# A change to a kernel

A Trainium2 kernel in raw Bass. Each change is traced through the code before it is run; then its result is given, and at the end why.

## The inputs

From the reference program:

~~~python
kernel_name = 'mk_gnn_preln_d4_gnn_r32_9aa2c1'
~~~

The reference program's inputs, by name, type and shape:

~~~text
x: float32 [3125, 256]
src: int32 [50000]
dst: int32 [50000]
edge_attr_5: float32 [50000, 5]
edge_weight: float32 [50000]
L0_gnn_edge_rep: float32 [6250, 256]
L0_gnn_W1: float32 [512, 256]
L0_gnn_g1: float32 [256]
L0_gnn_b1: float32 [256]
L0_gnn_W2a: float32 [256, 512]
L0_gnn_g2a: float32 [512]
L0_gnn_b2a: float32 [512]
L0_gnn_W2b: float32 [512, 256]
L0_gnn_g2b: float32 [256]
L0_gnn_b2b: float32 [256]
L0_gnn_epsilon: float32 []
L1_gnn_lin0_w: float32 [256, 256]
L1_gnn_lin0_b: float32 [256]
L1_gnn_conv_w: float32 [3, 256, 256]
L2_gnn_weight: float32 [256, 256]
L2_gnn_attn_l: float32 [4, 64]
L2_gnn_attn_r: float32 [4, 64]
L3_gnn_W1: float32 [256, 256]
L3_gnn_b1: float32 [256]
L3_gnn_W2: float32 [256, 256]
L3_gnn_b2: float32 [256]
L3_gnn_wa1: float32 [256]
L3_gnn_ba1: float32 [1]
L3_gnn_wa2: float32 [256]
L3_gnn_ba2: float32 [1]
~~~

## The kernel

This version passes the check below. Parts that the changes do not touch are left out, as marked.

~~~python
from contextlib import ExitStack
import concourse.bass as bass
from concourse import mybir
ALU = mybir.AluOpType
ACT = mybir.ActivationFunctionType
F32 = mybir.dt.float32
F32R = mybir.dt.float32r
BF16 = mybir.dt.bfloat16
F16 = mybir.dt.float16
U8 = mybir.dt.uint8
I32 = mybir.dt.int32
AX_X = mybir.AxisListType.X
P = 128
N = 3125
E = 50000
H = 256
NT = -(-N // P)
NP = NT * P
LAST = N - (NT - 1) * P
BLK = 448
NB = -(-N // BLK)
LD = NB * BLK
JH = H // P
NG = 7
NCH = 392
GRP = NCH // NG
NE = -(-E // P)
ROWS_E = E // P
LAST_E = E - ROWS_E * P
NBAT = NCH // 8
KS = 416
NPASS = KS // 8
KQ = KS // 2
PAT = 17152
assert GRP * NG == NCH and NBAT * 8 == NCH and NPASS * 8 == KS and (NCH * P + NT * (P - 1)) // P <= KS
BN_EPS = 1e-5
SPARE = NP * LD
TINY = 1e-20
HEADS = 4
OC = H // HEADS
# ... lines 41 to 44 left out
RING = 6
# ... lines 46 to 53 left out
LG = 5
# ... lines 55 to 59 left out
FRONT_BANKS = (0, 4, 5, 6, 7)
SORT_G = EARLY + -(-NBAT // 3)
LEFT = (GRP - SORT_G) * NG
# ... lines 63 to 74 stand in the diff
assert MID_W == PAIR_0 * 2 * NG and GRP % 2 == 0
class Signal:
    def __init__(self, sem):
        self.sem, self.n, self.extra = sem, 0, 0
    def on(self, ins, by=1):
        ins.then_inc(self.sem, by)
        self.n += by
        return self.n + self.extra
def wait(eng, sem, value):
    if isinstance(value, int) and value <= 0:
        return
    eng.wait_ge(sem, value)
# ... lines 87 to 130 left out
def gnn_kernel(nc, x, src, dst, edge_weight, edge_rep, W1, g1, b1, W2a, g2a, b2a, W2b, g2b, b2b,
# ... lines 132 to 145 left out
    with ExitStack() as ctx:
        def sb(name, shape, dt=F32):
            return ctx.enter_context(nc.sbuf_tensor(name, shape, dt))
        def sem(name):
            return ctx.enter_context(nc.semaphore(name))
# ... lines 151 to 157 stand in the diff
        tab_x = nc.dram_tensor("tab_x", (NP, XE), F32).ap()
        tab_l = nc.dram_tensor("tab_l", (NP, HEADS), F32).ap()
        counts_rows = counts[0:SPARE].rearrange("(r c) o -> r (c o)", c=LD)
        weights_rows = weights[0:SPARE].rearrange("(r c) o -> r (c o)", c=LD)
        W_ = NT * H
        reg_at = -(-nc.sbuf_base // 32) * 32
        reg = sb("reg", [P, 6 * W_])
        def rounded(name, at, n):
            return nc.alloc_sbuf_tensor_at(name, [P, n], F32R, offset=reg_at + 4 * at)
        def typed(name, at, n, dt):
            return nc.alloc_sbuf_tensor_at(name, [P, n], dt, offset=at)
        def view(at, *dims):
            n = 1
            for d in dims:
                n *= d
            v = reg[:, at:at + n]
            if len(dims) == 1:
                return v
            if len(dims) == 2:
                return v.rearrange("p (a b) -> p a b", a=dims[0])
            return v.rearrange("p (a b c) -> p a b c", a=dims[0], b=dims[1])
        RA, RB, RC, RD, RE, RF = (k * W_ for k in range(6))
        x_nat = view(RA, NT, H)
        g_nat = view(RB, NT, H)
# ... lines 182 to 186 left out
        zeros = ring_t[:, 0:BLK]
# ... lines 188 to 209 left out
        en, en_odd = view(RD, NT, H), view(RB, NT, H)
        F0 = RE
        unit_at = F0
        unit_hot = [typed(f"unit_hot{k}", reg_at + 4 * unit_at + 2 * k * 8 * P, 8 * P, BF16) for k in range(2)]
        at = F0 + 8 * P
        hot_s = [typed(f"hot_s{k}", reg_at + 4 * at + 2 * k * BLK, KS, BF16) for k in range(8)]; at += 4 * BLK
        hot_l = [typed(f"hot_l{k}", reg_at + 4 * at + 4 * k * P, 2 * P, BF16) for k in range(8)]; at += 8 * P
        lane, slot = view(at, NCH), view(at + NCH, NCH); at += 2 * NCH
        int_a, int_b = view(at, NCH).bitcast(I32), view(at + NCH, NCH).bitcast(I32); at += 2 * NCH
        mean_row = view(at, H); at += H
# ... lines 220 to 243 stand in the diff
        rows_at = (tuple(RF + DR + k * UW for k in range(ROWS)),) * 4 + (
            (RF + LD, RF + LD + UW, RD + ROWS * UW, RD + (ROWS + 1) * UW),)
        assert DR + ROWS * UW <= W_ and LD + 2 * UW <= W_ and (ROWS + 2) * UW <= W_
        supT, x0T, dinv_row = view(RD, JH, NP), view(RE, JH, NP), view(RF, DR)
        gT2 = view(RF, JH, NP)
        xt_nat, xt_edge = view(RD, NT, XW), view(RD + NT * XW, NT, XE)
# ... lines 250 to 275 left out
        t_hi, t_nlo, t_w, t_cell, t_c, t_wc, vals_c, pay1 = [table(k) for k in range(8)]
        dist = [dist0, pay1[:, 0:P]]
        cw4 = typed("cw4", wts_at + 4 * 8 * NCH, 4 * NCH, BF16)[:, :].rearrange("p (c f) -> p c f", f=4)
        assert 10 * NCH <= CONV
        ix_w = wts[:, CONV:CONV + NCH].bitcast(I32)
        vals_w = wts[:, CONV + NCH:CONV + 2 * NCH]
        ix_c = wts[:, CONV + 2 * NCH:CONV + 3 * NCH].bitcast(I32)
# ... lines 283 to 288 stand in the diff
        after_p = sb("after_p", [P, P])
        steps = sb("steps", [P, KS], F16)
        absg, nb_row = sb("absg", [P, H]), sb("nb_row", [P, H])
        tile_ix = sb("tile_ix", [P, KS], I32)
        consts = sb("consts", [P, 16])
        my_row, spare, k_col, t_col, neg_a = (
            consts[:, 0:1], consts[:, 1:1 + NG], consts[:, 8:12], consts[:, 12:16], sb("neg_a", [P, JH]))
# ... lines 296 to 304 left out
        sc = sb("sc", [P, 4, NT])
        dinv = sb("dinv", [P, NT])
        a2 = sb("a2", [P, NT])
        epsc = sb("epsc", [P, 4])
        i_src, i_dst = base_i, tot[:, :].bitcast(I32)
        el = sb("el", [P, NT, HEADS])
        al = sb("al", [P, NT, HEADS])
        am = sb("am", [P, 2, NT])
        cnt = am[:, 1, :]
# ... lines 314 to 322 stand in the diff
        memset_done, consts_ready, raw_ready, x_loaded, er_loaded, w_loaded, w1_loaded = names(
            "memset_done", "consts_ready", "raw_ready", "x_loaded", "er_loaded", "w_loaded", "w1_loaded")
        g_loaded, w1_signed, zeroed_c, zeroed_w, conv_loaded = names(
            "g_loaded", "w1_signed", "zeroed_c", "zeroed_w", "conv_loaded")
# ... lines 327 to 329 left out
        centred, tables_stored, cells_ready_cp, cells_stored, raw_cvt = names(
            "centred", "tables_stored", "cells_ready_cp", "cells_stored", "raw_cvt")
        totals_ready, scanned, tables_ready = names("totals_ready", "scanned", "tables_ready")
        hot_ready, sorted_n, low_ready, dist_ready, hw_ready, deg_done = names(
# ... lines 334 to 336 left out
        pair_loaded = [sem(f"pair_loaded{k}") for k in range(2)]
        pair_tested, pair_tot, pair_ready = names("pair_tested", "pair_tot", "pair_ready")
        r_loaded = [sem(f"r_loaded{k}") for k in range(2)]
        count_added, weight_added, pool_go = names("count_added", "weight_added", "pool_go")
        tile_col, tile_row, tile_ready = names("tile_col", "tile_row", "tile_ready")
        s_low_ready, s_ix_ready, low_T, low_copied, low_stored = names(
# ... lines 343 to 354 stand in the diff
        lhs_in, lhs_high, lhs_low = sem("lhs_in"), sem("lhs_high"), sem("lhs_low")
        bnn_var, bnn_std, bnn_scale, bnn_relu = sem("bnn_var"), sem("bnn_std"), sem("bnn_scale"), sem("bnn_relu")
        sup_tail = sem("sup_tail")
        gat_w_ready, xt_stored, gi_ready, gat_loaded, l_stored, x_plus = names(
            "gat_w_ready", "xt_stored", "gi_ready", "gat_loaded", "l_stored", "x_plus")
        edge_l = [sem(f"edge_l{s}") for s in range(NSPLIT)]
        edge_x = [sem(f"edge_x{s}") for s in range(NSPLIT)]
        gi_cleared = sem("gi_cleared")
        exp_in, exp_out = sem("exp_in"), sem("exp_out")
        late_rows, xi_ready, xj_ready, out_t, stored = names("late_rows", "xi_ready", "xj_ready", "out_t", "stored")
        tail0, x_added = sem("tail0"), sem("x_added")
        def nat(d, rows=NP):
            return d[0:(NT - 1) * P].rearrange("(t p) c -> p t c", p=P)
# ... lines 368 to 373 left out
        def bcast(v, n):
            return v.unsqueeze(2).to_broadcast([v.shape[0], v.shape[1], n])
        def empty_bank(eng, g, also=()):
            eng.wait_ge(filled, g + 1)
# ... lines 378 to 383 stand in the diff
        def unit(q):
            return q // PU, q % PU // GU, q % GU // 2, q % 2
# ... lines 386 to 395 left out
        def lhs_split(pi, part):
            return lhs_r[lhs_at[pi][part]][:, :].rearrange("p (t c) -> p t c", c=H)
# ... lines 398 to 403 left out
        def high_rows(q):
# ... lines 405 to 415 left out
            else:
                nc.scalar.activation(high, ring[q % RING][:, 0:w], ACT.Identity,
                                     scale=dinv[:, t:t + 1]).then_inc(rows_high, 1)
        def low_rows(q):
            pi, _, t, _ = unit(q)
            w = unit_width(q)
            rows, high, low = ring[q % RING][:, 0:w], rows_split(pi, q)[:, 0:w].bitcast(F32), low_part(q)[:, 0:w]
# ... lines 423 to 426 left out
            else:
                nc.vector.scalar_tensor_tensor(low, rows, dinv[:, t:t + 1], high, ALU.mult,
                                               ALU.subtract).then_inc(rows_low, 1)
# ... lines 430 to 438 left out
        def _(sp):
            sp.wait_ge(memset_done, 1)
            full = 3 * P * P
            for raw, dram in ((raw_dst, dst), (raw_src, src), (raw_w, edge_weight)):
                sp.dma_start(raw[:, 0:3, :], dram[0:full].rearrange("(b p e) -> p b e", p=P, e=P)).then_inc(raw_ready, 16)
                sp.dma_start(raw[0:ROWS_E - 3 * P, 3, :], dram[full:ROWS_E * P].rearrange("(p e) -> p e", e=P)).then_inc(raw_ready, 16)
# ... lines 445 to 455 stand in the diff
                    sp.dma_start(rows[t * P:(t + 1) * P].rearrange("r (a b) -> r a b", a=NB), wide).then_inc(zeroed, 16)
                sp.dma_start(flat[SPARE:SPARE + n * P].rearrange("(a p) o -> p (a o)", p=P), zeros[:, 0:n]).then_inc(zeroed, 16)
            sp.wait_ge(low_copied, 1)
            sp.dma_start(low_rows_d[0:3 * P].rearrange("(b p) e -> p b e", p=P),
                         low_sb[:, 0:3 * P].rearrange("p (b e) -> p b e", e=P)).then_inc(low_stored, 16)
            sp.dma_start(low_rows_d[3 * P:KS], low_sb[4 * P - KS:P, 3 * P:4 * P]).then_inc(low_stored, 16)
            sp.wait_ge(low_stored, 32)
            def load_cells(g):
                sp.wait_ge(same_ready, cells_free(g))
                k, _ = cells_slot(g)
                sp.dma_start(cells_b[k], cells[g * NG:(g + 1) * NG].rearrange("a e -> (a e)").unsqueeze(0).to_broadcast([P, NG * P])).then_inc(r_loaded[k], 16)
            def load_low(i):
                if i >= 2:
                    sp.wait_ge(oT_ready, i - 1)
                sp.dma_start(dr[i % 2][:, :], low_rows_d[8 * i:8 * i + 8].rearrange("a e -> (a e)").unsqueeze(0).to_broadcast([P, 8 * P])).then_inc(dr_loaded[i % 2], 16)
            def store_z(s):
# ... lines 472 to 478 stand in the diff
                if i + 2 < NPASS:
                    load_low(i + 2)
                store_z(2 * i)
                store_z(2 * i + 1)
                for q in range(4 * i, 4 * i + 4):
                    if TESTED.get(q, GRP) + 2 < GRP:
# ... lines 485 to 491 stand in the diff
                sp.dma_start(cells_b[i % 2], cells[g * NG:(g + 1) * NG].rearrange("a e -> (a e)").unsqueeze(0).to_broadcast([P, NG * P])).then_inc(pair_loaded[i % 2], 16)
            sp.wait_ge(same_ready, NG * GRP)
# ... lines 494 to 501 stand in the diff
            def load_unit(q):
                pi, gi, t, h = unit(q)
# ... lines 504 to 509 left out
            def stream(pi):
                if pi == 1:
                    sp.wait_ge(weight_added, 16 * NE)
# ... lines 513 to 560 left out
        def _(pool):
# ... lines 562 to 575 left out
            def add_count(k):
                if k % NG == 0:
                    pool.wait_ge(cells_ready, k // NG + 1)
                    wait(pool, count_added, 16 * k)
# ... lines 580 to 582 left out
            def add_weight(k):
                if k < MID_W and k % NG == 0:
                    pool.wait_ge(cells_ready, k // NG + 1)
                    wait(pool, weight_added, 16 * k)
# ... lines 587 to 590 left out
                    pool.sem_inc(pool_go, 1)
                pool.indirect_dma_start(weights, bass.IndirectOffsetOnAxis(ap=ix_w[:, k:k + 1], axis=0),
# ... lines 593 to 599 stand in the diff
            done_c = done_w = 0
            def add_counts(n):
                nonlocal done_c
                for k in range(done_c, min(NE, done_c + n)):
                    add_count(k)
                done_c = min(NE, done_c + n)
# ... lines 606 to 611 left out
            add_counts(W_FROM)
            pool.wait_ge(zeroed_w, 16 * (NT + 1))
            while done_c < C_FIRST:
                add_counts(NG)
# ... lines 616 to 626 stand in the diff
                add_counts(NG)
                add_weights(W_MID[k % len(W_MID)])
            assert done_w == MID_W
            add_weights(NE)
            pool.memset(i_src[:, :], N).then_inc(gi_cleared, 1)
            pool.memset(i_dst[:, :], N).then_inc(gi_cleared, 1)
            pool.wait_ge(gi_cleared, 2)
            full = (NT - 1) * P
            for ix, dram in ((i_src, src), (i_dst, dst)):
                pool.dma_start(ix[:, 0:NT - 1], dram[0:full].rearrange("(t p) -> p t", p=P)).then_inc(gi_ready, 16)
                pool.dma_start(ix[0:LAST, NT - 1:NT], dram[full:N].unsqueeze(1)).then_inc(gi_ready, 16)
            pool.wait_ge(gi_ready, 64)
            pool.wait_ge(l_stored, 16)
            for s in range(NSPLIT):
                for t in range(s * LG, (s + 1) * LG):
                    pool.indirect_dma_start(el[:, t, :], None, tab_l,
                                            bass.IndirectOffsetOnAxis(ap=i_src[:, t:t + 1], axis=0)).then_inc(edge_l[s], 16)
# ... lines 644 to 651 left out
        def _(act):
# ... lines 653 to 655 left out
            def layernorm(k, before=lambda q: None, stage=None, dest=None):
                def apply(q):
                    act.wait_ge(ln_scale, k * (NT // LG) + q + 1)
                    for t in range(q * LG, (q + 1) * LG):
                        act.activation(g_nat[:, t, :], x_nat[:, t, :], ACT.Relu, bias=sc[:, 3, t:t + 1],
                                       scale=sc[:, 2, t:t + 1]).then_inc(ln_out, 1)
# ... lines 662 to 707 left out
            def load_cells(g):
                wait(act, same_ready, cells_free(g))
                k, _ = cells_slot(g)
                act.dma_start(cells_b[k], cells[g * NG:(g + 1) * NG].rearrange("a e -> (a e)").unsqueeze(0).to_broadcast([P, NG * P])).then_inc(r_loaded[k], 16)
# ... lines 712 to 722 left out
            load_cells(2)
            copy_pairs("P", g_nat)
# ... lines 725 to 733 stand in the diff
                for c in range(8 * i, 8 * i + 8):
                    wait(act, sorted_n, c - 7)
                    h, u = hot_l[c % 8], unit_hot[i % 2][:, c % 8 * P:(c % 8 + 1) * P]
                    act.activation(h[:, 0:P], u, ACT.Copy, scale=pay1[:, c:c + 1])
                    act.activation(h[:, P:2 * P], u, ACT.Copy, scale=pay2[:, c:c + 1]).then_inc(lanes_ready, 1)
                if i % 3 == 0:
                    load_cells(EARLY + i // 3 + 2)
                if i == 30:
                    act.wait_ge(centred, 2)
                    act.wait_ge(tables_stored, 16 * 4)
# ... lines 744 to 759 stand in the diff
            def high_lhs(pi, s, dest, got):
                act.wait_ge(lhs_in, lhs_step(pi, s))
                act.activation(dest, got, ACT.Copy).then_inc(lhs_high, 1)
            def high_step(pi, s):
                ts = slice(s * LG, (s + 1) * LG)
                got = en if pi == 0 else view(lhs_at[pi][1], NT, H)
# ... lines 766 to 773 left out
            for stage, dest, nj in (("h2", h2T, 2 * JH), ("h3", h3T, JH)):
                if stage == "h3":
                    act.wait_ge(filled, number["h2", (2 * JH - 1, NB - 1)] + 1)
                for j in range(nj):
# ... lines 778 to 784 left out
                    for b in range(NB):
                        act.activation(dest[:, j, b * BLK:(b + 1) * BLK], dest[:, j, b * BLK:(b + 1) * BLK], ACT.Relu,
                                       bias=sc[:, 3, j:j + 1], scale=sc[:, 2, j:j + 1]).then_inc(bnn_relu, 1)
# ... lines 788 to 791 left out
            for j in range(JH):
                for b in range(NB):
                    bank = empty_bank(act, number["x0", (j, b)])
                    emptied(act.activation(x0T[:, j, b * BLK:(b + 1) * BLK], bank[:, 0:BLK], ACT.Relu,
                                           bias=vec[:, V0["lin0_b"] + j:V0["lin0_b"] + j + 1]))
# ... lines 797 to 815 left out
            for j in range(JH):
                for b in range(NB):
                    bank = empty_bank(act, number["xi", (j, b)])
                    emptied(act.activation(xiT[:, j, b * BLK:(b + 1) * BLK], bank[:, 0:BLK], ACT.Identity,
                                           bias=vec[:, V0["ab1"] + j:V0["ab1"] + j + 1]))
            for b in range(NB):
                bank = empty_bank(act, number["a1", (b,)])
                emptied(act.activation(a1row[:, b * BLK:(b + 1) * BLK], bank[:, 0:BLK], ACT.Identity,
                                       bias=epsc[:, 1:2]))
# ... lines 825 to 841 left out
        def _(pe):
# ... lines 843 to 987 left out
            for b, o in enumerate((0, P, 2 * P, KS - P)):
                m = pe.transpose(ps[6][:, b * P:(b + 1) * P], s_low[:, o:o + P], ident[:, :])
            m.then_inc(low_T, 1)
            pe.wait_ge(tile_ready, 1)
            pe.wait_ge(low_copied, 1)
# ... lines 993 to 998 stand in the diff
                    pe.wait_ge(z_ready, q - 1)
                if q % 4 == 0:
# ... lines 1001 to 1010 stand in the diff
                pe.wait_ge(low_ready, c + 1)
                pe.matmul(deg_bank[:, 0:2 * NT], low[c % 4], hw[c // 8 % 2][:, c % 8, :], start=(c == 0), stop=(c == NCH - 1),
                          skip_group_check=True).then_inc(deg_done, 1)
# ... lines 1014 to 1037 stand in the diff
                for q in range(4 * i, 4 * i + 4):
                    wait(pe, en_added, 2 * (q - 3))
                    for k in (2 * q, 2 * q + 1):
# ... lines 1041 to 1046 stand in the diff
                for y in range(NG):
                    for k in range(NG):
                        o = (k * NG + y) * P
                        m = pe.matmul(pair_bank_w[i % 2][:, 4 * y:4 * y + 4], cross[i % 2][:, o:o + P],
                                      cw4[:, (2 * (PAIR_0 + i) + 1) * NG + k, :], start=(k == 0), stop=(k == NG - 1),
                                      skip_group_check=True)
# ... lines 1053 to 1102 left out
        def _(v):
            step = Signal(ctx.enter_context(nc.semaphore("dve_step")))
            loop_signals = [step]
            def do(ins):
                v.wait_ge(step.sem, step.on(ins))
# ... lines 1108 to 1141 left out
            def max_zero(t):
                return v.tensor_scalar(t, t, 0.0, None, ALU.max)
# ... lines 1144 to 1193 left out
            def group_cells(g):
                v.wait_ge(same_tot, g + 1)
                gs = slice(g * NG, (g + 1) * NG)
                got = tot_bank[:, 0:4 * NG].rearrange("p (k f) -> p k f", f=4)
# ... lines 1198 to 1208 left out
            for t in range(NT):
                wait(v, totals_ready, t - 1)
                v.tensor_scalar(masks[:, t % 2 * NCH:(t % 2 + 1) * NCH], t_hi, float(t), None, ALU.is_equal, ALU.add,
                                accum_out=tot[:, t:t + 1]).then_inc(totals_ready, 1)
            do(v.tensor_copy(cols_ps, cols[:, :]))
# ... lines 1214 to 1220 stand in the diff
            do(v.tensor_scalar(sign, sign, 2.0, -1.0, ALU.mult, ALU.add))
            do(v.tensor_tensor(absg[:, :], absg[:, :], sign, ALU.mult))
            v.wait_ge(w1_loaded, 16)
            v.tensor_tensor(w1[:, :, :], w1[:, :, :], sign.unsqueeze(1).to_broadcast([P, 2 * JH, H]), ALU.mult).then_inc(w1_signed, 1)
# ... lines 1225 to 1245 left out
            for t in range(NT):
# ... lines 1247 to 1251 left out
                last = v.copy_predicated(pos, mask_t, scan[t % 2])
# ... lines 1253 to 1261 left out
            def centre(k, nat_t):
                bank = empty_bank(v, number["mean", (k,)])
                v.tensor_scalar(mean_row, bank[:, 0:H], 1.0 / N, None, ALU.mult).then_inc(drained_v, 1)
                after(number["mean", (k,)])
                v.tensor_tensor(nat_t, nat_t, mean_row.unsqueeze(1).to_broadcast([P, NT, H]), ALU.subtract).then_inc(centred, 1)
                v.wait_ge(centred, k + 1)
            def one_hots(i):
                wait(v, lanes_ready, 8 * (i - 1))
                v.tensor_tensor(unit_hot[i % 2][:, :].rearrange("p (k e) -> p k e", k=8), cols_ps.unsqueeze(1).to_broadcast([P, 8, P]),
                                bcast(lane[:, 8 * i:8 * i + 8], P), ALU.is_equal).then_inc(unit_ready, 1)
                for c in range(8 * i, 8 * i + 8):
                    wait(v, sorted_n, c - 7)
# ... lines 1274 to 1279 stand in the diff
                wait(v, deg_done, 8 * (i - 1))
                cs, h = slice(8 * i, 8 * i + 8), hw[i % 2]
                do(v.tensor_tensor(h[:, :, NT:2 * NT], cols_ps[:, 0:NT].unsqueeze(1).to_broadcast([P, 8, NT]), bcast(t_hi[:, cs], NT),
                                   ALU.is_equal))
                v.tensor_tensor(h[:, :, 0:NT], h[:, :, NT:2 * NT], bcast(t_w[:, cs], NT), ALU.mult).then_inc(hw_ready, 1)
            for i in range(NBAT):
# ... lines 1286 to 1288 left out
                if i == 33:
                    v.wait_ge(q_high_ready, 1)
                    v.tensor_tensor(q_low[:, :], q_nat.rearrange("p t c -> p (t c)"), lhs_r[RB][:, :].bitcast(F32), ALU.subtract).then_inc(q_ready, 1)
# ... lines 1292 to 1297 left out
            v.wait_ge(sorted_n, NCH)
# ... lines 1299 to 1303 left out
            v.tensor_scalar(s_low, sort_bank[1][:, 0:KS], -1.0, None, ALU.add).then_inc(s_low_ready, 1)
            v.wait_ge(tile_row, 1)
            v.tensor_copy(tile_ix[0:1, :], ps[7][0:1, 0:KS]).then_inc(tile_ready, 1)
            v.wait_ge(low_T, 1)
            v.tensor_copy(low_sb[:, :], ps[6][:, :]).then_inc(low_copied, 1)
            v.wait_ge(zeroed_c, 16 * (NT + 1))
            v.wait_ge(zeroed_w, 16 * (NT + 1))
            def destination_T(i):
# ... lines 1312 to 1382 stand in the diff
                                ALU.is_equal).then_inc(hotd_ready, 1)
            def messages(i):
                v.wait_ge(z_loaded[i % 3], 16 * (i // 3 + 1))
# ... lines 1386 to 1396 stand in the diff
                    v.wait_ge(m_sum, q + 1)
                    wait(v, en_added, k - 1)
                    at_t = (en, en_odd)[k % 2][:, bass.ds(tiles[k % 8], 1), :]
# ... lines 1400 to 1405 stand in the diff
                for k in range(NG):
                    c = (2 * (PAIR_0 + i) + 1) * NG + k
# ... lines 1408 to 1410 left out
            def pair_cells(i):
# ... lines 1412 to 1414 left out
                got = pair_bank_w[i % 2][:, 0:4 * NG].rearrange("p (k f) -> p k f", f=4)
# ... lines 1416 to 1439 left out
            def edge_new(s):
                for t in range(s * LG, (s + 1) * LG):
                    last = v.scalar_tensor_tensor(en[:, t, :], nb_row[:, :], cnt[:, t:t + 1], en[:, t, :], ALU.mult, ALU.subtract)
# ... lines 1443 to 1464 left out
            for r, (stage, src_T, nj, gam, bet) in enumerate((("h2", h2T, 2 * JH, "g2a", "b2a"), ("h3", h3T, JH, "g2b", "b2b"))):
                for j in range(nj):
                    for b in range(NB):
                        v.wait_ge(drained_a, nth[number[stage, (j, b)]])
                        last = v.bn_stats(stats[:, j * NB + b, :], src_T[:, j, b * BLK:min(N, (b + 1) * BLK)])
# ... lines 1470 to 1637 left out
~~~

## The check

Each version is built for the chip and then run in the instruction-level simulator with its race detector on. The run must end, and the outputs must be finite and agree with the reference within bounds. A version can fail by a data race, a semaphore race, a deadlock, NaN or inf, wrong values, a read of memory that it has not written, or a refusal by the build. The simulator fills memory that was never written with NaN and refuses most reads of bytes that still belong to an earlier tile.

## Change 1, to the kernel above

~~~diff
--- before.py
+++ after.py
@@ -63,12 +63,14 @@
 TESTS = [range(q * LEFT // KQ, (q + 1) * LEFT // KQ) for q in range(KQ)]
 TESTED = {q: SORT_G + n // NG for q in range(KQ) for n in TESTS[q] if n % NG == NG - 1}
 assert len(TESTED) == GRP - SORT_G
-ZS, SQ = 8, 4
+ZS = 8
+ZW = 2 * H + 8
+P_PART = 7
 C_FIRST = 112
-C_PER = 1
-W_FROM, W_PER, W_MID = 42, 7, (7, 7, 4, 3, 7)
+C_EVERY = 8
+W_FROM, W_PER, W_MID = 42, 7, (4,) * 15 + (3,)
 FIRST_W = -(-max(0, C_FIRST - W_FROM) // NG) * W_PER
-LEFT_C = -(-(NE - -(-(C_FIRST + KS // 4 * C_PER) // NG) * NG) // NG)
+LEFT_C = -(-(NE - -(-(C_FIRST + KS // C_EVERY) // NG) * NG) // NG)
 MID_W = -(-FIRST_W // NG) * NG + sum(W_MID[k % len(W_MID)] for k in range(LEFT_C))
 PAIR_0 = -(-MID_W // (2 * NG))
 PAIRS = GRP // 2 - PAIR_0
@@ -151,7 +153,7 @@
         ctx.enter_context(nc.allow_non_contiguous_dma(reason="channel vectors onto partitions"))
         counts = nc.dram_tensor("counts", (SPARE + NG * P, 1), F32).ap()
         weights = nc.dram_tensor("weights", (SPARE + 2 * NG * P, 1), F32).ap()
-        tab_p = nc.dram_tensor("tab_p", (NP, H), F32).ap()
+        tab_p = nc.dram_tensor("tab_p", (NP, 2 * H), F32).ap()
         zbuf = nc.dram_tensor("zbuf", (P, KS, H), F32).ap()
         cells = nc.dram_tensor("cells", (NCH, P), F32).ap()
         low_rows_d = nc.dram_tensor("low_rows_d", (KS, P), BF16).ap()
@@ -220,24 +222,31 @@
         assert at <= F0 + W_
         tmp_s = [view(at + k * KS, KS) for k in range(2)]; at += 2 * KS
         low_sb = typed("low_sb", reg_at + 4 * at, 4 * P, BF16); at += 2 * P
-        assert at <= F0 + 11264
-        gp = view(F0, 8, H)
-        Z_AT = F0 + 8 * H
-        zz = [view(Z_AT + k * 2 * H, 2 * H) for k in range(ZS)]
-        zsq = [view(Z_AT + (ZS + k) * 2 * H, 2 * H) for k in range(SQ)]
-        assert (ZS + SQ) * 2 * H <= 24 * H
-        def z_both(q):
-            return view(Z_AT + q % ZS * 2 * H, 2, (ZS + q % SQ - q % ZS) * 2 * H)[:, :, 0:2 * H]
-        zsum = view(F0, 4 * H)
-        dr = [typed(f"dr{k}", reg_at + 4 * (F0 + 32 * H) + 2 * k * 8 * P, 8 * P, BF16) for k in range(2)]
-        oT = [rounded(f"oT{k}", F0 + 36 * H + k * 8 * P, 8 * P) for k in range(2)]
+        low_sb_end = at
+        at = F0 + 28 * H
+        p_high_r = [rounded(f"p_high_r{k}", at + k * P_PART * H, P_PART * H) for k in range(2)]
+        p_high = [t[:, :].bitcast(F32).rearrange("p (t c) -> p t c", c=H) for t in p_high_r]
+        assert low_sb_end <= at and at + 2 * P_PART * H <= 6 * W_ - NG * P
+        gp_r = rounded("gp_r", F0, 8 * 2 * H)
+        gp = gp_r[:, :].bitcast(F32).rearrange("p (k c) -> p k c", c=2 * H)
+        Z_AT = F0 + 16 * H
+        zz = [view(Z_AT + k * ZW, ZW) for k in range(ZS)]
+        def z_rows(q):
+            return view(Z_AT + q % ZS * ZW + 2, 2, H + 2)[:, :, 0:H]
+        at = Z_AT + ZS * ZW
+        dr = [typed(f"dr{k}", reg_at + 4 * at + 2 * k * 8 * P, 8 * P, BF16) for k in range(2)]
+        at += 8 * P
+        oT = [rounded(f"oT{k}", at + k * 8 * P, 8 * P) for k in range(2)]
+        at += 2 * 8 * P
+        ident_r = rounded("ident_r", at, P)
+        assert at + P <= 6 * W_ - NG * P and at >= F0 + 28 * H + 2 * P_PART * H
         at = F0 + 44 * H
         low = [view(at + k * P, P) for k in range(4)]
         dist0 = view(at + 4 * P, P)
         assert at + 5 * P <= 6 * W_ - NG * P
         zin = [view(F0 + 8 * H + k * 8 * H, 8, H) for k in range(3)]
         hot_d = [view(F0 + k * 8 * P, 8, P) for k in range(2)]
-        var_t, mean_t = view(F0, H), view(F0 + H, H)
+        diag_t = view(F0, JH, P)
         uT, h2T, h3T = view(RD, JH, NP), view(RE, 2 * JH, NP), view(RD, JH, NP)
         lhs_at = ((RB, RE), (RB, RC), (RB, RC), (RB, RC), (RB, RE))
         DR = (NB - 1) * BLK
@@ -283,6 +292,8 @@
         s_ix = w1_flat[:, 0:KS].bitcast(I32)
         s_low = w1_flat[:, KS:2 * KS]
         ident = sb("ident", [P, P])
+        bn_c = sb("bn_c", [P, 8, JH])
+        g_col, b_col = sb("g_col", [P, JH]), sb("b_col", [P, JH])
         ones = sb("ones", [P, P])
         cols = sb("cols", [P, P])
         prior = sb("prior", [P, P])
@@ -314,9 +325,9 @@
         banks = ctx.enter_context(nc.psum_tensor("banks", [P, 8 * 512], F32))
         ps = [banks[:, k * 512:(k + 1) * 512] for k in range(8)]
         pair_bank_w = (ps[1], ps[6])
-        deg_bank, tot_bank, stat_bank, sort_bank = ps[0], ps[1], ps[4], (ps[4], ps[5])
+        deg_bank, tot_bank, stat_bank, sort_bank = ps[0], ps[1], (ps[6], ps[7]), (ps[4], ps[5])
         mask, cols_ps = banks[:, 2 * 512:2 * 512 + NG * P], banks[:, 2 * 512 + NG * P:4 * 512]
-        nb_ps, zacc = ps[2][:, 0:H], banks[:, 6 * 512:8 * 512]
+        nb_ps = ps[2][:, 0:H]
         assert NG * P + P == 2 * 512
         def names(*given):
             return [sem(n) for n in given]
@@ -343,12 +354,14 @@
             "s_low_ready", "s_ix_ready", "low_T", "low_copied", "low_stored")
         gathered = [sem(f"gathered{k}") for k in range(8)]
         dr_loaded = [sem(f"dr_loaded{k}") for k in range(2)]
-        oT_ready, zq_done, z_ready, sq_ready, z_acc = names("oT_ready", "zq_done", "z_ready", "sq_ready", "z_acc")
+        oT_ready, zq_done, z_ready, z_acc, pads_ready = names("oT_ready", "zq_done", "z_ready", "z_acc", "pads_ready")
+        p_high_ready, p_low_ready = names("p_high_ready", "p_low_ready")
+        p_stored = [sem(f"p_stored{k}") for k in range(2)]
         z_stored = [sem(f"z_stored{k}") for k in range(ZS // 2)]
-        stat_done, bn_var, bn_std, edge_bn, deg_var, deg_std, abs_a, a_cols, gT_scaled = names(
-            "stat_done", "bn_var", "bn_std", "edge_bn", "deg_var", "deg_std", "abs_a", "a_cols", "gT_scaled")
+        bn_var, bn_std, deg_var, deg_std, nb_ready, nb_rows, gT_scaled = names(
+            "bn_var", "bn_std", "deg_var", "deg_std", "nb_ready", "nb_rows", "gT_scaled")
         z_loaded = [sem(f"z_loaded{k}") for k in range(3)]
-        hotd_ready, msg_ready, m_sum, en_added = names("hotd_ready", "msg_ready", "m_sum", "en_added")
+        hotd_ready, msg_ready, m_sum, en_added, en_cleared = names("hotd_ready", "msg_ready", "m_sum", "en_added", "en_cleared")
         ring_full = [sem(f"ring_full{k}") for k in range(RING)]
         ring_used, att_sig, att_mul = sem("ring_used"), sem("att_sig"), sem("att_mul")
         rows_high, rows_low = sem("rows_high"), sem("rows_low")
@@ -378,6 +391,7 @@
             return ps[bank_of[g]]
         def tiles_of(key, per):
             return range(key[-1] * per, min(NT, key[-1] * per + per))
+        p_parts = [range(a, min(NT, a + P_PART)) for a in range(0, NT, P_PART)]
         passes = ["agg0", "agg10", "agg11", "agg12", "agg3"]
         GU = 2 * NT
         PU = len(GROUPS) * GU
@@ -445,11 +459,13 @@
                 sp.dma_start(raw[ROWS_E - 3 * P:ROWS_E - 3 * P + 1, 3, 0:LAST_E],
                              dram[ROWS_E * P:E].unsqueeze(0)).then_inc(raw_ready, 16)
             sp.dma_start(absg[:, :], g1.unsqueeze(0).to_broadcast([P, H])).then_inc(g_loaded, 16)
-            sp.dma_start(nb_row[:, :], b1.unsqueeze(0).to_broadcast([P, H])).then_inc(g_loaded, 16)
+            sp.dma_start(g_col[:, :], g1.rearrange("(j p) -> p j", p=P)).then_inc(g_loaded, 16)
+            sp.dma_start(b_col[:, :], b1.rearrange("(j p) -> p j", p=P)).then_inc(g_loaded, 16)
             sp.dma_start(epsc[:, 0:1], epsilon.unsqueeze(0).to_broadcast([P, 1])).then_inc(g_loaded, 16)
             sp.dma_start(w1[:, :, :], W1.rearrange("(j p) n -> p j n", p=P)).then_inc(w1_loaded, 16)
             sp.wait_ge(memset_done, 2)
-            sp.dma_start(tab_p[N:NP], zeros[0:NP - N, 0:H]).then_inc(tables_stored, 16)
+            sp.dma_start(tab_p[N:NP].rearrange("r (a b) -> r a b", a=2),
+                         zeros[0:NP - N, 0:H].unsqueeze(1).to_broadcast([NP - N, 2, H])).then_inc(tables_stored, 16)
             wide = zeros.unsqueeze(1).to_broadcast([P, NB, BLK])
             for rows, flat, zeroed, n in ((counts_rows, counts, zeroed_c, NG), (weights_rows, weights, zeroed_w, 2 * NG)):
                 for t in range(NT):
@@ -472,7 +488,7 @@
                 sp.wait_ge(z_ready, 2 * s + 2)
                 for q in (2 * s, 2 * s + 1):
                     sp.dma_start(zbuf[:, 2 * q:2 * q + 2, :],
-                                 zz[q % ZS].rearrange("p (a c) -> p a c", c=H)).then_inc(z_stored[s % (ZS // 2)], 16)
+                                 z_rows(q)).then_inc(z_stored[s % (ZS // 2)], 16)
             load_low(0)
             load_low(1)
             for i in range(NPASS):
@@ -485,7 +501,6 @@
                         load_cells(TESTED[q] + 2)
             for s in range(ZS // 2):
                 sp.wait_ge(z_stored[s], 32 * len(range(s, KQ // 2, ZS // 2)))
-            sp.wait_ge(z_acc, KQ)
             def load_pair(i):
                 wait(sp, pair_tested, NG * (i - 1))
                 g = 2 * (PAIR_0 + i)
@@ -494,8 +509,8 @@
             load_pair(0)
             load_pair(1)
             for i in range(NPASS):
-                if i == 2:
-                    sp.wait_ge(stat_done, 1)
+                if i == 0:
+                    sp.wait_ge(z_acc, KQ)
                 if i >= 3:
                     sp.wait_ge(m_sum, 4 * (i - 2))
                 sp.dma_start(zin[i % 3], zbuf[:, 8 * i:8 * i + 8, :]).then_inc(z_loaded[i % 3], 16)
@@ -593,7 +608,7 @@
                                         vals_w[:, k:k + 1], None, compute_op=ALU.add).then_inc(weight_added, 16)
             def gather(k):
                 if k >= 8 and k % 2 == 0:
-                    pool.wait_ge(z_ready, (k - 8) // 2 + 1)
+                    pool.wait_ge(zq_done, (k - 8) // 2 + 1)
                     pool.sem_inc(pool_go, 1)
                 pool.indirect_dma_start(gp[:, k % 8, :], None, tab_p,
                                         bass.IndirectOffsetOnAxis(ap=s_ix[:, k:k + 1], axis=0)).then_inc(gathered[k % 8], 16)
@@ -616,11 +631,13 @@
                 add_weights(W_PER)
             pool.wait_ge(s_ix_ready, 1)
             pool.wait_ge(tables_stored, 16 * 4)
+            for k in range(2):
+                pool.wait_ge(p_stored[k], 16 * (len(p_parts[k::2]) + 2 * ((len(p_parts) - 1) % 2 == k)))
             pool.sem_inc(pool_go, 1)
             for k in range(KS):
                 gather(k)
-                if k % 4 == 3:
-                    add_counts(C_PER)
+                if k % C_EVERY == C_EVERY - 1:
+                    add_counts(1)
             add_counts(-done_c % NG)
             add_weights(-done_w % NG)
             for k in range(-(-(NE - done_c) // NG)):
@@ -725,9 +742,27 @@
             load_cells(3)
             load_cells(5)
             act.wait_ge(centred, 1)
-            act.dma_start(nat(tab_p), g_nat[:, 0:NT - 1, :]).then_inc(tables_stored, 16)
-            act.dma_start(tab_p[(NT - 1) * P:(NT - 1) * P + 48], g_nat[0:48, NT - 1, :]).then_inc(tables_stored, 16)
-            act.dma_start(tab_p[(NT - 1) * P + 48:N], g_nat[48:LAST, NT - 1, :]).then_inc(tables_stored, 16)
+            def store_rows(got, t0, part, s):
+                cs = slice(part * H, (part + 1) * H)
+                end = t0 + got.shape[1]
+                full = min(end, NT - 1)
+                act.dma_start(tab_p[t0 * P:full * P, cs].rearrange("(t p) c -> p t c", p=P),
+                              got[:, 0:full - t0, :]).then_inc(s, 16)
+                if end == NT:
+                    o, k = full * P, full - t0
+                    act.dma_start(tab_p[o:o + 48, cs], got[0:48, k, :]).then_inc(s, 16)
+                    act.dma_start(tab_p[o + 48:N, cs], got[48:LAST, k, :]).then_inc(s, 16)
+            for k, ts in enumerate(p_parts):
+                n = len(ts)
+                if k >= 2:
+                    act.wait_ge(p_stored[k % 2], 16 * (k // 2))
+                    act.wait_ge(p_low_ready, k - 1)
+                act.activation(p_high_r[k % 2][:, 0:n * H].rearrange("p (t c) -> p t c", c=H),
+                               g_nat[:, ts[0]:ts[-1] + 1, :], ACT.Copy).then_inc(p_high_ready, 1)
+                act.wait_ge(p_high_ready, k + 1)
+                store_rows(p_high[k % 2][:, 0:n, :], ts[0], 0, p_stored[k % 2])
+            act.wait_ge(p_low_ready, len(p_parts))
+            store_rows(lhs_split(0, 0).bitcast(F32), 0, 1, tables_stored)
             load_cells(4)
             for i in range(NBAT):
                 act.wait_ge(unit_ready, i + 1)
@@ -744,16 +779,25 @@
                     act.activation(lhs_r[RB][:, :], q_nat, ACT.Copy).then_inc(q_high_ready, 1)
             for i in range(NPASS):
                 for q in range(4 * i, 4 * i + 4):
-                    act.wait_ge(z_ready, q + 1)
-                    act.activation(zsq[q % SQ], zz[q % ZS], ACT.Square).then_inc(sq_ready, 1)
-                    for c in (2 * q, 2 * q + 1) if i < NBAT else ():
-                        act.activation(dist[c % 2], cols[:, :], ACT.Abs, bias=t_nlo[:, c:c + 1]).then_inc(dist_ready, 1)
-                        act.wait_ge(dist_ready, c + 1)
-                        wait(act, deg_done, c - 3)
-                        act.activation(low[c % 4], dist[c % 2], ACT.Relu, bias=1.0, scale=-1.0).then_inc(low_ready, 1)
-            act.wait_ge(g_loaded, 48)
+                    act.wait_ge(zq_done, q + 1)
+                    if q == 0:
+                        act.wait_ge(pads_ready, 1)
+                    if q >= ZS:
+                        act.wait_ge(z_stored[q // 2 % (ZS // 2)], 32 * (q // ZS))
+                        act.wait_ge(z_acc, q - ZS + 1)
+                    act.activation(z_rows(q), ps[4 + q % 2].rearrange("p (a c) -> p a c", c=H), ACT.Copy).then_inc(z_ready, 1)
+            act.wait_ge(g_loaded, 64)
             act.wait_ge(bn_var, 1)
-            act.activation(var_t, var_t, ACT.Sqrt).then_inc(bn_std, 1)
+            act.activation(bn_c[:, 3, :], bn_c[:, 2, :], ACT.Sqrt).then_inc(bn_std, 1)
+            for at_t in (en, en_odd):
+                act.activation(at_t, zeros[:, 0:H].unsqueeze(1).to_broadcast([P, NT, H]), ACT.Copy).then_inc(en_cleared, 1)
+            for c in range(NCH):
+                if c % 8 == 0:
+                    wait(act, m_sum, 4 * (c // 8 - 1))
+                act.activation(dist[c % 2], cols[:, :], ACT.Abs, bias=t_nlo[:, c:c + 1]).then_inc(dist_ready, 1)
+                act.wait_ge(dist_ready, c + 1)
+                wait(act, deg_done, c - 3)
+                act.activation(low[c % 4], dist[c % 2], ACT.Relu, bias=1.0, scale=-1.0).then_inc(low_ready, 1)
             act.wait_ge(deg_var, 1)
             act.activation(sc[:, 1, :], sc[:, 0, :], ACT.Sqrt).then_inc(deg_std, 1)
             act.activation(gT[:, :, :], gT[:, :, :], ACT.Identity, scale=epsc[:, 3:4]).then_inc(gT_scaled, 1)
@@ -993,6 +1037,7 @@
             pe.wait_ge(q_ready, 1)
             q_high = lhs_r[RB][:, :].rearrange("p (t c) -> p t c", c=H)
             q_lo = q_low[:, :].rearrange("p (t c) -> p t c", c=H)
+            gp_rows = gp_r[:, :].rearrange("p (k c) -> p k c", c=2 * H)
             tiles = [None] * KS
             def add_q(q):
                 if q >= 2:
@@ -1001,10 +1046,25 @@
                     pe.wait_ge(oT_ready, q // 4 + 1)
                     tiles[2 * q:2 * q + 8] = [pe.value_load(tile_ix[0:1, k:k + 1], min_val=0, max_val=NT - 1) for k in range(2 * q, 2 * q + 8)]
                 for k in (2 * q, 2 * q + 1):
+                    pe.wait_ge(gathered[k % 8], 16 * (k // 8 + 1))
+                bank, s = ps[4 + q % 2], 2 * q % 8
+                for part in range(2):
+                    pe.matmul(bank[:, 0:2 * H], ident_r[:, :], gp_rows[:, s:s + 2, part * H:(part + 1) * H],
+                              start=part == 0, stop=False, skip_group_check=True)
+                for k in (2 * q, 2 * q + 1):
                     for part in (q_high, q_lo):
-                        m = pe.matmul(ps[4 + q % 2][:, k % 2 * H:(k % 2 + 1) * H], oT[q // 4 % 2][:, k % 8 * P:(k % 8 + 1) * P],
-                                      part[:, bass.ds(tiles[k], 1), :], start=part is q_high, stop=part is q_lo)
+                        m = pe.matmul(bank[:, k % 2 * H:(k % 2 + 1) * H], oT[q // 4 % 2][:, k % 8 * P:(k % 8 + 1) * P],
+                                      part[:, bass.ds(tiles[k], 1), :], start=False, stop=part is q_lo, skip_group_check=True)
                 m.then_inc(zq_done, 1)
+            def square_sums(q):
+                pe.wait_ge(z_ready, q + 1)
+                for k in range(2):
+                    for j in range(JH):
+                        o = 2 + k * (H + 2) + j * P
+                        a = o - 2 if j == 0 else o
+                        m = pe.matmul(stat_bank[j][:, 0:P + 2], zz[q % ZS][:, o:o + P], zz[q % ZS][:, a:a + P + 2],
+                                      start=(q == 0 and k == 0), stop=(q == KQ - 1 and k == 1))
+                m.then_inc(z_acc, 1)
             def degrees(c):
                 if c % 8 == 0:
                     pe.wait_ge(hw_ready, c // 8 + 1)
@@ -1014,24 +1074,19 @@
             for i in range(NPASS):
                 for q in range(4 * i, 4 * i + 4):
                     add_q(q)
-                    if i and i <= NBAT:
-                        degrees(2 * q - 8)
-                        degrees(2 * q - 7)
+                    if q >= 2:
+                        square_sums(q - 2)
                     if q - 2 in TESTED:
                         group_totals(TESTED[q - 2])
+            square_sums(KQ - 2)
+            square_sums(KQ - 1)
             for q in (KQ - 2, KQ - 1):
                 if q in TESTED:
                     group_totals(TESTED[q])
-            pe.wait_ge(z_acc, KQ + 1)
-            for part in range(2):
-                for k in range(2):
-                    o = (2 * part + k) * H
-                    m = pe.matmul(stat_bank[:, part * H:(part + 1) * H], ones[:, :], zsum[:, o:o + H], start=(k == 0), stop=(k == 1))
-            m.then_inc(stat_done, 1)
-            pe.wait_ge(abs_a, 1)
+            pe.wait_ge(nb_ready, 1)
             for j in range(JH):
-                m = pe.transpose(ps[5][:, j * P:(j + 1) * P], absg[:, j * P:(j + 1) * P], ident[:, :])
-            m.then_inc(a_cols, 1)
+                m = pe.matmul(nb_ps[:, j * P:(j + 1) * P], bn_c[:, 7, j:j + 1].to_broadcast([P, P]), ident[:, :], start=True, stop=True)
+            m.then_inc(nb_rows, 1)
             for i in range(NPASS):
                 pe.wait_ge(hotd_ready, i + 1)
                 pe.wait_ge(msg_ready, i + 1)
@@ -1041,6 +1096,9 @@
                         m = pe.matmul(ps[4 + q % 4][:, k % 2 * H:(k % 2 + 1) * H], hot_d[i % 2][:, k % 8, :], zin[i % 3][:, k % 8, :],
                                       start=True, stop=True)
                     m.then_inc(m_sum, 1)
+                    if i < NBAT:
+                        degrees(2 * q)
+                        degrees(2 * q + 1)
             def pair_totals(i):
                 pe.wait_ge(pair_tested, NG * (i + 1))
                 wait(pe, pair_ready, i - 1)
@@ -1214,7 +1272,7 @@
             do(v.memset(mask[:, 0:(NG - 1) * P], 1.0))
             do(v.tensor_copy(mask[:, (NG - 1) * P:NG * P], prior[:, :]))
             equal_group(0)
-            v.wait_ge(g_loaded, 48)
+            v.wait_ge(g_loaded, 64)
             sign = scan[0][:, 0:H]
             v.tensor_scalar(epsc[:, 3:4], epsc[:, 0:1], 1.0, None, ALU.add)
             do(v.tensor_scalar(sign, absg[:, :], 0.0, None, ALU.is_ge))
@@ -1274,6 +1332,12 @@
                     v.tensor_scalar(hot_s[c % 8][:, :], steps[:, :], slot[:, c:c + 1], None, ALU.is_equal).then_inc(hot_ready, 1)
             for k, nat_t in enumerate((g_nat, q_nat)):
                 centre(k, nat_t)
+            do(v.tensor_copy(ident_r[:, :], ident[:, :]))
+            for k, ts in enumerate(p_parts):
+                tiles_k = slice(ts[0], ts[-1] + 1)
+                v.wait_ge(p_high_ready, k + 1)
+                v.tensor_tensor(lhs_split(0, 0)[:, tiles_k, :], g_nat[:, tiles_k, :], p_high[k % 2][:, 0:len(ts), :],
+                                ALU.subtract).then_inc(p_low_ready, 1)
             group_cells(2)
             equal_group(3)
             def degree_rows(i):
@@ -1312,71 +1376,46 @@
                 v.wait_ge(dr_loaded[i % 2], 16 * (i // 2 + 1))
                 wait(v, zq_done, 4 * (i - 1))
                 v.tensor_scalar(oT[i % 2][:, :], dr[i % 2][:, :], my_row, None, ALU.is_equal).then_inc(oT_ready, 1)
-            def add_z(q):
-                for k in (2 * q, 2 * q + 1):
-                    v.wait_ge(gathered[k % 8], 16 * (k // 8 + 1))
-                v.wait_ge(zq_done, q + 1)
-                wait(v, z_stored[q // 2 % (ZS // 2)], 32 * (q // ZS))
-                k = 2 * q % 8
-                v.tensor_tensor(zz[q % ZS], ps[4 + q % 2],
-                                gp[:, k:k + 2, :].rearrange("p a c -> p (a c)"), ALU.add).then_inc(z_ready, 1)
-            zacc2 = zacc.rearrange("p (a b) -> p a b", a=2)
-            def sum_z(q):
-                v.wait_ge(sq_ready, q + 1)
-                if q == 0:
-                    v.tensor_copy(zacc2, z_both(0)).then_inc(z_acc, 1)
-                    return
-                v.wait_ge(z_acc, q)
-                v.tensor_tensor(zacc2, zacc2, z_both(q), ALU.add).then_inc(z_acc, 1)
+            z_ring = view(Z_AT, ZS, ZW)
+            v.wait_ge(low_stored, 32)
+            v.memset(z_ring[:, :, 0:2], 1.0)
+            v.memset(z_ring[:, :, H + 2:H + 4], 1.0)
+            v.memset(z_ring[:, :, 2 * H + 4:2 * H + 6], 1.0).then_inc(pads_ready, 1)
             destination_T(0)
             for i in range(NPASS):
                 if i + 1 < NPASS:
                     destination_T(i + 1)
-                if i < NBAT:
-                    degree_rows(i)
                 for q in range(4 * i, 4 * i + 4):
-                    add_z(q)
-                    if q >= 2:
-                        sum_z(q - 2)
                     if q - 4 in TESTED:
                         group_cells(TESTED[q - 4])
                     for n in TESTS[q]:
                         equal_cells(SORT_G + n // NG, n % NG)
-            sum_z(KQ - 2)
-            sum_z(KQ - 1)
-            v.wait_ge(z_acc, KQ)
-            v.tensor_copy(zsum, zacc).then_inc(z_acc, 1)
-            v.memset(en, 0.0)
-            v.memset(en_odd, 0.0)
             for q in range(KQ - 4, KQ):
                 if q in TESTED:
                     group_cells(TESTED[q])
-            v.wait_ge(stat_done, 1)
-            do(v.tensor_scalar(mean_t, stat_bank[:, 0:H], 1.0 / E, None, ALU.mult))
-            do(v.tensor_tensor(var_t, mean_t, mean_t, ALU.mult))
-            do(v.scalar_tensor_tensor(var_t, stat_bank[:, H:2 * H], 1.0 / E, var_t, ALU.mult, ALU.subtract))
-            do(max_zero(var_t))
-            v.tensor_scalar(var_t, var_t, BN_EPS, None, ALU.add).then_inc(bn_var, 1)
-            v.wait_ge(deg_done, NCH)
-            do(v.tensor_copy(cnt, deg_bank[:, NT:2 * NT]))
-            do(v.tensor_scalar(dinv[:, :], deg_bank[:, 0:NT], 0.0, None, ALU.is_gt))
-            do(v.tensor_tensor(sc[:, 2, :], deg_bank[:, 0:NT], dinv[:, :], ALU.mult))
-            do(v.tensor_tensor(sc[:, 2, :], sc[:, 2, :], dinv[:, :], ALU.subtract))
-            v.tensor_scalar(sc[:, 0, :], sc[:, 2, :], 1.0, None, ALU.add).then_inc(deg_var, 1)
+            v.wait_ge(z_acc, KQ)
+            mean_c, sq_c, var_c, std_c, a_c, ra_c, bt_c, nb_c = (bn_c[:, k, :] for k in range(8))
+            for j in range(JH):
+                o = 2 if j == 0 else 0
+                v.tensor_tensor(diag_t[:, j, :], stat_bank[j][:, o:o + P], ident[:, :], ALU.mult)
+                last = v.tensor_scalar(mean_c[:, j:j + 1], stat_bank[j][:, 0:1] if j == 0 else stat_bank[j][:, P:P + 1], 1.0 / E, None, ALU.mult)
+            do(last)
+            do(v.tensor_reduce(sq_c, diag_t, AX_X, ALU.add))
+            do(v.tensor_tensor(var_c, mean_c, mean_c, ALU.mult))
+            do(v.scalar_tensor_tensor(var_c, sq_c, 1.0 / E, var_c, ALU.mult, ALU.subtract))
+            do(max_zero(var_c))
+            v.tensor_scalar(var_c, var_c, BN_EPS, None, ALU.add).then_inc(bn_var, 1)
+            do(v.tensor_scalar(bt_c, g_col[:, :], 0.0, None, ALU.is_ge))
+            do(v.tensor_scalar(bt_c, bt_c, 2.0, -1.0, ALU.mult, ALU.add))
+            do(v.tensor_tensor(bt_c, g_col[:, :], bt_c, ALU.mult))
             v.wait_ge(bn_std, 1)
-            do(v.reciprocal(var_t, var_t))
-            do(v.tensor_tensor(absg[:, :], absg[:, :], var_t, ALU.mult))
-            v.tensor_scalar(absg[:, :], absg[:, :], TINY, None, ALU.max).then_inc(abs_a, 1)
-            v.wait_ge(abs_a, 1)
-            do(v.reciprocal(var_t, absg[:, :]))
-            do(v.tensor_tensor(nb_row[:, :], nb_row[:, :], var_t, ALU.mult))
-            do(v.tensor_tensor(nb_row[:, :], mean_t, nb_row[:, :], ALU.subtract))
-            do(v.tensor_copy(nb_ps, nb_row[:, :]))
-            v.wait_ge(deg_std, 1)
-            do(v.reciprocal(sc[:, 2, :], sc[:, 1, :]))
-            do(v.tensor_tensor(dinv[:, :], dinv[:, :], sc[:, 2, :], ALU.mult))
-            v.wait_ge(a_cols, 1)
-            do(v.tensor_scalar(neg_a[:, :], ps[5][:, 0:H].rearrange("p (j c) -> p j c", j=JH)[:, :, 0], -1.0, None, ALU.mult))
+            do(v.reciprocal(a_c, std_c))
+            do(v.tensor_tensor(a_c, bt_c, a_c, ALU.mult))
+            do(v.tensor_scalar(a_c, a_c, TINY, None, ALU.max))
+            do(v.reciprocal(ra_c, a_c))
+            do(v.tensor_tensor(nb_c, b_col[:, :], ra_c, ALU.mult))
+            v.tensor_tensor(nb_c, mean_c, nb_c, ALU.subtract).then_inc(nb_ready, 1)
+            do(v.tensor_scalar(neg_a[:, :], a_c, -1.0, None, ALU.mult))
             def destinations(i):
                 wait(v, m_sum, 4 * (i - 1))
                 v.tensor_tensor(hot_d[i % 2], cols_ps.unsqueeze(1).to_broadcast([P, 8, P]), bcast(s_low[:, 8 * i:8 * i + 8], P),
@@ -1386,11 +1425,17 @@
                 v.tensor_tensor(zin[i % 3], zin[i % 3], nb_ps.unsqueeze(1).to_broadcast([P, 8, H]),
                                 ALU.max).then_inc(msg_ready, 1)
             destinations(0)
+            v.wait_ge(nb_rows, 1)
+            do(v.tensor_copy(nb_row[:, :], nb_ps))
             messages(0)
+            v.wait_ge(en_cleared, 2)
+            degree_rows(0)
             for i in range(NPASS):
                 if i + 1 < NPASS:
                     destinations(i + 1)
                     messages(i + 1)
+                if i + 1 < NBAT:
+                    degree_rows(i + 1)
                 tiles = [v.value_load(tile_ix[0:1, k:k + 1], min_val=0, max_val=NT - 1) for k in range(8 * i, 8 * i + 8)]
                 for k in range(8 * i, 8 * i + 8):
                     q = k // 2
@@ -1400,6 +1445,15 @@
                     v.tensor_tensor(at_t, at_t, ps[4 + q % 4][:, k % 2 * H:(k % 2 + 1) * H].unsqueeze(1), ALU.add).then_inc(en_added, 1)
             v.wait_ge(en_added, KS)
             do(v.tensor_tensor(en, en, en_odd, ALU.add))
+            v.wait_ge(deg_done, NCH)
+            do(v.tensor_copy(cnt, deg_bank[:, NT:2 * NT]))
+            do(v.tensor_scalar(dinv[:, :], deg_bank[:, 0:NT], 0.0, None, ALU.is_gt))
+            do(v.tensor_tensor(sc[:, 2, :], deg_bank[:, 0:NT], dinv[:, :], ALU.mult))
+            do(v.tensor_tensor(sc[:, 2, :], sc[:, 2, :], dinv[:, :], ALU.subtract))
+            v.tensor_scalar(sc[:, 0, :], sc[:, 2, :], 1.0, None, ALU.add).then_inc(deg_var, 1)
+            v.wait_ge(deg_std, 1)
+            do(v.reciprocal(sc[:, 2, :], sc[:, 1, :]))
+            do(v.tensor_tensor(dinv[:, :], dinv[:, :], sc[:, 2, :], ALU.mult))
             def pair_tests(i):
                 v.wait_ge(pair_loaded[i % 2], 16 * (i // 2 + 1))
                 wait(v, pair_tot, i - 1)
~~~

### Trace

**Step 1. Hunks, in order.**
- Constants: ZS=8, ZW=520, P_PART=7, C_EVERY=8, new W_MID; LEFT_C, MID_W and PAIR_0 follow.
- `tab_p` widens to 2H columns.
- SBUF map: `p_high_r`, `gp_r`, `zz` with pads, `dr`, `oT`, `ident_r`, `diag_t`; `zsq` and `zsum` go.
- New `bn_c`, `g_col`, `b_col`.
- PSUM: `stat_bank` = ps[6], ps[7]; `zacc` goes.
- Semaphores: `pads_ready`, `p_high_ready`, `p_low_ready`, `p_stored[2]`, `nb_ready`, `nb_rows`, `en_cleared`; several dropped.
- SP: column loads, wide zero rows, padded z store, `z_acc` wait moved.
- Pool: gather paced by `zq_done`, waits on `p_stored`, fewer counts.
- ACT: split of P, z evacuation, clears, degree rows after the passes.
- PE: identity matmuls add the gathered rows; `square_sums`; nb transpose by matmul; degrees beside messages.
- Vector: `ident_r`, P low part, pads, new statistics, moved degree work.

**Step 2. Counts.** NE=391, KS=416. FIRST_W=70. C: 112+52=164, rounded to 168; LEFT_C=ceil(223/7)=32. MID_W=70+2·63=196, PAIR_0=14, and 14·14=196 satisfies the assert. On Pool, `add_counts(-done_c % NG)` adds 4, then 32 rounds follow. `done_w == MID_W` holds.

**Step 3. g_loaded.** absg, g_col, b_col and epsc are four DMAs, so 64; both printed waits say 64. `nb_row` is now written by `v.tensor_copy(nb_row[:, :], nb_ps)` after `nb_rows`.

**Step 4. SBUF map, in words from F0 (W_=6400).** mean_row ends at 5664, tmp_s at 6496, low_sb at 6752 ≤ 7168.
- p_high[0] is 7168..8960, p_high[1] is 8960..10752.
- gp is 0..4096; zz is 4096..8256.
- dr[0] is 8256..8768, dr[1] 8768..9280.
- oT[0] is 9280..10304, oT[1] 10304..11328; ident_r 11328..11456.
- low starts at 11264.
So zz slots 5 to 7, both dr and oT lie over p_high. ident_r does not, as the assert demands.

**Step 5. Pads and indices of square_sums.** z_rows covers 2..258 and 260..516 of a slot; pads are 0:2, 258:260 and 516:518. For k=0, j=0: o=2, a=0, columns 0..130: ones then data; mean in column 0, diagonal from column 2. For k=1, j=1: o=388, ending at 518 ≤ 520; mean in column 128, diagonal from 0. The vector code uses the same offsets. One start per bank, at q=0, k=0, and nothing else writes banks 6 and 7 in between. The earlier contents are drained, since PE waits on `low_copied` and `tile_ready`. Values agree.

**Step 6. z loop.** `add_q(q)` waits on `z_ready` q-1 for its bank. q=0: ACT waits on zq_done 1 and pads_ready. q=8: z_stored[0] ≥ 32 and z_acc ≥ 1, which `square_sums(0)` gave after `add_q(2)`. q=207: z_stored[3] ≥ 32·25, z_acc ≥ 200. Gather k=8 waits on zq_done 1. No cycle appears. The identity matmul has `start=part == 0` over all 512 columns and the rest accumulate, which fits the bank rule.

**Step 7. Can gp overwrite a live hot buffer?** gp covers unit_hot, hot_s, hot_l and part of lane. The gathers wait on `s_ix_ready`, derived from the finished sort. Closed by that wait.

**Step 8. P split.** p_parts has 7, 7, 7 and 4 tiles. ACT writes p_high[k%2]; for k=2 it waits on p_stored[0] ≥ 16 and p_low_ready 1, for k=3 on p_stored[1] ≥ 16 and p_low_ready 2. Part 2 is read by a DMA from p_high[0]; part 3 by three DMAs from p_high[1], words 8960..9984. Pool waits on p_stored[0] ≥ 32 and p_stored[1] ≥ 64: the counts are right. The low part overwrites g_nat in place and is stored under `tables_stored`; ACT waits for 64 before reusing RB at i=30.

**Step 9. Who orders the part 2 and part 3 stores before p_high is reused?** Three of the reuses:
- ACT's z writes wait on zq_done, hence gathered, hence Pool's p_stored waits. Closed.
- `v.memset(z_ring[:, :, 0:2], 1.0)` writes slot 6 at 7216 and slot 7 at 7736, inside p_high[0]. The wait before it is `v.wait_ge(low_stored, 32)`, with zeroed_c and zeroed_w earlier.
- SP `load_low(0)` writes dr[0], inside p_high[0], after `low_stored` 32 only; oT[0] at 9280 is written after dr_loaded.

low_stored comes from SP after low_copied, which vector gives. Vector's own history has p_low_ready, the sort, tile_row, low_T and q_high_ready. The last leads to ACT's `act.wait_ge(tables_stored, 16 * 4)`. That counts SP's zero rows and the three low-part DMAs, not p_stored. Those were issued from ACT after the part 2 and part 3 stores, but the Trainium skill's DMA page says completion is not FIFO per issuing engine and that only the full semaphore count shows a DMA finished.

p_stored is a new name, waited on only in ACT's k=2 and k=3 trips (parts 0 and 1) and on Pool before the gathers. Pool's next signal to this chain is a gather, which vector's memset and SP's load_low(0) do not await. So the DMA read of part 2 and the memset and dr[0] writes are unordered. Part 3's read and oT[0] share 9280..9984, unordered as well.

**Step 10. Statistics and nb.** Vector waits on z_acc 208, then reads ps[6] and ps[7]. The chain a=|g|/std, nb=mean−b/a is per channel. PE writes bank 2 after nb_ready while vector reads cols_ps in bank 3; no shared bank. mask's last printed read precedes nb_ready on vector.

**Step 11. Moved degree work.** c=16: ACT waits on m_sum 4; PE trip i needs low_ready 8i+8, allowed at m_sum 4(i−1). `degree_rows(i+1)` waits on deg_done 8i, from trip i−1. No cycle. low overlaps ident_r and oT, but ACT writes it after bn_var, hence after z_acc 208. en and en_odd are cleared after the same point. The place of hw is in left-out lines.

**Step 12. gp as F32R.** Rows rounded by ACT and vector go out and return as raw F32 bytes into a rounded tensor. No dtype cast occurs. The Trainium skill does not say whether a builder check objects.

**Step 13. Weighing.** Counts, statistics and ring waits hold. The fault met first is the reuse of p_high by pads, dr and oT without a wait on its last stores. In time the stores finish long before, so values would likely survive, but no semaphore carries the order. A race report is forecast; the main doubt is whether the detector lets the later low-part stores on ACT's queue stand for the earlier ones.

Verdict before the run: it fails with a data race (chance of passing: 37 in 100).

### Result

The version passed the check.

## Why change 1 passed

A near version failed with a data race:

~~~text
RaceCondition: Single-core race (core 0)
WRITE(reg) without proper synchronization with prior op READ(q_low_55) which is PE instruction #4654, but this WRITE is only synchronized with PE instructions through #4638.
Prior Instruction I-26042 :  PE Matmult out=[dt.float32@banks_set+2304:[[4096, 128], [1, 256]]] in=[dt.float32r@q_low_55_set:R[PE_tmp_26040][[6400, 128], [1, 256]], dt.float32r@oT1_81_set+640:[[1024, 128], [1, 128]]] start_tensor_calc=False stop_tensor_calc=True tile_size=(128, 128) tile_position=(0, 0)  update:S[zq_done]++1
Current Instruction I-38129 : DVE Memset out=[dt.float32@reg_set+19200:[[38400, 128], [1, 6400]]] mode=Const constant=0 
~~~

From that version to this one:

~~~diff
--- before.py
+++ after.py
@@ -362,5 +362,5 @@
             "bn_var", "bn_std", "deg_var", "deg_std", "nb_ready", "nb_rows", "gT_scaled")
         z_loaded = [sem(f"z_loaded{k}") for k in range(3)]
-        hotd_ready, msg_ready, m_sum, en_added = names("hotd_ready", "msg_ready", "m_sum", "en_added")
+        hotd_ready, msg_ready, m_sum, en_added, en_cleared = names("hotd_ready", "msg_ready", "m_sum", "en_added", "en_cleared")
         ring_full = [sem(f"ring_full{k}") for k in range(RING)]
         ring_used, att_sig, att_mul = sem("ring_used"), sem("att_sig"), sem("att_mul")
@@ -790,4 +790,6 @@
             act.wait_ge(bn_var, 1)
             act.activation(bn_c[:, 3, :], bn_c[:, 2, :], ACT.Sqrt).then_inc(bn_std, 1)
+            for at_t in (en, en_odd):
+                act.activation(at_t, zeros[:, 0:H].unsqueeze(1).to_broadcast([P, NT, H]), ACT.Copy).then_inc(en_cleared, 1)
             for c in range(NCH):
                 if c % 8 == 0:
@@ -1389,6 +1391,4 @@
                     for n in TESTS[q]:
                         equal_cells(SORT_G + n // NG, n % NG)
-            v.memset(en, 0.0)
-            v.memset(en_odd, 0.0)
             for q in range(KQ - 4, KQ):
                 if q in TESTED:
@@ -1426,8 +1426,9 @@
                                 ALU.max).then_inc(msg_ready, 1)
             destinations(0)
-            degree_rows(0)
             v.wait_ge(nb_rows, 1)
             do(v.tensor_copy(nb_row[:, :], nb_ps))
             messages(0)
+            v.wait_ge(en_cleared, 2)
+            degree_rows(0)
             for i in range(NPASS):
                 if i + 1 < NPASS:
~~~

The easiest place to break is the reuse of RD and RB. `add_q` reads `q_low` and `q_high` there up to q=207, and `en` and `en_odd` are then zeroed in the same words.

The old kernel cleared them on Vector, but there Vector ran `add_z` with `v.wait_ge(zq_done, q + 1)` up to 208 first. The change moves that evacuation to ACT. Vector's last printed zq_done wait before the end of the passes is then in `destination_T(51)`: 4·50=200. Its `same_tot` waits in `group_cells` can carry it further along PE's queue: the message's #4638 is only 16 PE instructions before #4654, closer than zq_done 200 would give. Neither wait reaches the last read.

The near version kept `v.memset(en, 0.0)` there, before `v.wait_ge(z_acc, KQ)`. Its message shows just that: the DVE Memset at 19200 = RD, against a PE read of `q_low` that increments zq_done, #4654, with Vector ordered only through #4638. The rule, from the message, is that a write needs a wait reaching another engine's last read.

This version clears on ACT, which has waited `act.wait_ge(zq_done, q + 1)` to 208 and also `bn_var`. That signal follows Vector's z_acc 208. Vector adds into `en` only after `v.wait_ge(en_cleared, 2)`.

On a chip. No chip run of this version is shown, and a pass in the simulator leaves that open.

The trace in hindsight. Step 9 went wrong. It closed the `p_high` question against `act.wait_ge(tables_stored, 16 * 4)` by quoting that completion is not FIFO per issuing engine. The DMA page's example is a later DMA on one engine; the page also says each engine's increment lands only after every earlier write from that engine.

The main low-part store, `store_rows(lhs_split(0, 0).bitcast(F32), 0, 1, tables_stored)`, spans 128 partitions on both sides, so it uses all 16 engines and was issued from ACT after the part stores. Its full count therefore likely covers them. ACT's `q_high_ready` carries that to Vector before the memset, and `low_copied` carries it to SP. How the detector models this is not run.

Step 9 also omitted slot 5, whose last pad begins at 7212. Step 11 closed the clears in one clause: right, but without naming the last PE readers of RD and RB or showing that Vector's own waits stop short of them.

To carry over. When a wait-bearing step moves to another engine, recheck every later write on the old engine that relied on that wait. Before calling an earlier DMA unordered, work out which engines the later awaited DMA uses.
